# A change to a kernel

A Trainium2 kernel in Tile. Each change is traced through the code before it is run; then its result is given, and at the end why.

## The inputs

From the reference program:

~~~python
kernel_name = 'mk_adj_preln_d2_adj_256_fd6e89'
def setup_inputs(seed: int = 0):
    np.random.seed(seed)
    _w = jnp.asarray
    def _rec_inputs():
        import jax
        import jax.numpy as jnp
        _gk = jax.random.key(seed)
        x = -0.0002928 + 1 * jax.random.normal(jax.random.fold_in(_gk, 1), (16, 1024, 256), jnp.float32)
        _a = jax.random.bernoulli(jax.random.fold_in(_gk, 2), 0.0078125, (1024, 1024))
        _a = jnp.logical_or(_a, jnp.swapaxes(_a, -1, -2))
        _a = jnp.logical_or(_a, jnp.eye(1024, dtype=bool))
        _af = _a.astype(jnp.float32)
        _af = _af * jax.random.uniform(jax.random.fold_in(_gk, 3), (1024, 1024), jnp.float32, 0.05, 5.06092)
        adj = _af
        return x, adj
    x, adj = _rec_inputs()
    def _L0_gnn_setup():
        import jax, jax.numpy as jnp
        import numpy as np
        HEADS = 4
        key = jax.random.key(seed)
        k1, k2, k3 = jax.random.split(key, 3)
        B, N, C = (16, 1024, 256)
        x = jax.random.normal(k1, (B, N, C), dtype=jnp.float32)
        para = jnp.ones((1, C, 32, 32), dtype=jnp.float32)
        adj = jax.random.normal(k2, (N, N), dtype=jnp.float32)
        kv_w = jax.random.normal(k3, (C, 2 * C), dtype=jnp.float32) * 0.02
        return {'x': x, 'para': para, 'adj': adj, 'kv_w': kv_w}
    _L0_gnn_all = _L0_gnn_setup()
    _L0_gnn_in = {k: v for k, v in _L0_gnn_all.items() if k in ('para', 'kv_w', )}
    del _L0_gnn_all
    def _L1_gnn_setup():
        import jax, jax.numpy as jnp
        import numpy as np
        EPS = 1e-05
        def _batchnorm(x, gamma, beta):
            mu = jnp.mean(x, axis=0)
            var = jnp.var(x, axis=0)
            return (x - mu) * jax.lax.rsqrt(var + EPS) * gamma + beta
        key = jax.random.key(seed)
        ks = jax.random.split(key, 4)
        b, n, d, h, o = (32, 2048, 256, 512, 256)
        features = jax.random.normal(ks[0], (b, n, d), dtype=jnp.float32)
        A = jax.random.uniform(ks[1], (n, n), dtype=jnp.float32)
        lim1 = float(np.sqrt(6.0 / (d + h)))
        W1 = jax.random.uniform(ks[2], (h, d), minval=-lim1, maxval=lim1, dtype=jnp.float32)
        b1 = jnp.zeros((h,), jnp.float32)
        lim2 = float(np.sqrt(6.0 / (h + o)))
        W2 = jax.random.uniform(ks[3], (o, h), minval=-lim2, maxval=lim2, dtype=jnp.float32)
        b2 = jnp.zeros((o,), jnp.float32)
        g1 = jnp.ones((h,), jnp.float32)
        be1 = jnp.zeros((h,), jnp.float32)
        g2 = jnp.ones((o,), jnp.float32)
        be2 = jnp.zeros((o,), jnp.float32)
        return {'features': features, 'A': A, 'W1': W1, 'b1': b1, 'g1': g1, 'be1': be1, 'W2': W2, 'b2': b2, 'g2': g2, 'be2': be2}
    _L1_gnn_all = _L1_gnn_setup()
    _L1_gnn_in = {k: v for k, v in _L1_gnn_all.items() if k in ('W1', 'b1', 'g1', 'be1', 'W2', 'b2', 'g2', 'be2', )}
    del _L1_gnn_all
    return {
        "x": x,
        "adj": adj,
        "L0_gnn_para": _L0_gnn_in["para"],
        "L0_gnn_kv_w": _L0_gnn_in["kv_w"],
        "L1_gnn_W1": _L1_gnn_in["W1"],
        "L1_gnn_b1": _L1_gnn_in["b1"],
        "L1_gnn_g1": _L1_gnn_in["g1"],
        "L1_gnn_be1": _L1_gnn_in["be1"],
        "L1_gnn_W2": _L1_gnn_in["W2"],
        "L1_gnn_b2": _L1_gnn_in["b2"],
        "L1_gnn_g2": _L1_gnn_in["g2"],
        "L1_gnn_be2": _L1_gnn_in["be2"],
    }
~~~

## The kernel

This version passes the check below. Parts that the changes do not touch are left out, as marked.

~~~python
import math
from contextlib import ExitStack
import concourse.bass as bass
import concourse.tile as tile
from concourse import mybir
from concourse.bass import ts
from concourse.masks import make_identity
from concourse._compat import with_exitstack
F32 = mybir.dt.float32
AF = mybir.ActivationFunctionType
ALU = mybir.AluOpType
AX = mybir.AxisListType
PSUM = bass.MemoryType.PSUM
DRAM = bass.MemoryType.DRAM
P = 128
EPS = 1e-5
HEADS = 4
ENG = mybir.EngineType
I32 = mybir.dt.int32
AHEAD = 5
LIMIT = 1e18
@with_exitstack
# ... lines 23 to 39 left out
):
    nc = tc.nc
    B, N, C = x.shape
    HD = C // HEADS
    F1 = W1.shape[0]
    NC = N // P
    CC = C // P
    FC = F1 // P
    NH = N // 512
    TT = B * N // 512
    G = 4
    SCALE = (1.0 + 1e-06) / (math.sqrt(HD) + 1e-06)
    const = ctx.enter_context(tc.tile_pool(name="fconst", bufs=1))
    dram = ctx.enter_context(tc.tile_pool(name="fdram", bufs=1, space=DRAM))
    ps_s = ctx.enter_context(tc.tile_pool(name="fps_s", bufs=3, space=PSUM))
    ps_o = ctx.enter_context(tc.tile_pool(name="fps_o", bufs=1, space=PSUM))
    ps_t = ctx.enter_context(tc.tile_pool(name="fps_t", bufs=1, space=PSUM))
    x1_d = [dram.tile([N, C], F32, tag=f"fx1_{b}", name=f"fx1_{b}") for b in range(B)]
    z1_d = [dram.tile([P, FC, 512], F32, tag=f"fz1_{t}", name=f"fz1_{t}") for t in range(TT)]
    ident = const.tile([P, P], F32, tag="ident", name="f_ident")
    make_identity(nc, ident)
    ones = const.tile([P, 32], F32, tag="ones", name="f_ones")
    nc.vector.memset(ones, 1.0)
    mhalf = const.tile([P, NC], F32, tag="mhalf", name="f_mhalf")
    nc.vector.memset(mhalf, -0.5)
    def column(src, n, name):
        t = const.tile([P, n], F32, tag=name, name=f"f_{name}")
        nc.gpsimd.dma_start(t, src.rearrange("(f p) -> p f", p=P))
        return t
    b1_t, g1_t, be1_t = column(b1, FC, "b1"), column(g1, FC, "g1"), column(be1, FC, "be1")
    b2_t, g2_t, be2_t = column(b2, CC, "b2"), column(g2, CC, "g2"), column(be2, CC, "be2")
    lasting = ctx.enter_context(tc.tile_pool(name="flasting", bufs=1))
    LASTING = ["z"] * 6 + ["w2n", "w2T"]
    st1 = const.tile([P, FC, TT, 6], F32, tag="st1", name="f_st1")
    rec = const.tile([P, B, NC, HEADS], F32, tag="rec", name="f_rec")
    def batchnorm_affine(st, n, gamma, beta, name, offset=None):
        mv = const.tile([P, n, 2], F32, tag=f"{name}_mv", name=f"f_{name}_mv")
        for f in range(n):
            nc.vector.bn_aggr(mv[:, f, :], st[:, f, :, :].rearrange("p t s -> p (t s)"))
        var = const.tile([P, n], F32, tag=f"{name}_var", name=f"f_{name}_var")
        nc.vector.tensor_scalar_add(var, mv[:, :, 1], EPS)
        rstd = const.tile([P, n], F32, tag=f"{name}_rstd", name=f"f_{name}_rstd")
        nc.gpsimd.tensor_tensor(rstd, var, mhalf[:, :n], ALU.pow)
        s = const.tile([P, n], F32, tag=f"{name}_s", name=f"f_{name}_s")
# ... lines 84 to 86 left out
        ms = const.tile([P, n], F32, tag=f"{name}_ms", name=f"f_{name}_ms")
        nc.vector.tensor_mul(ms, mv[:, :, 0], s)
        t = const.tile([P, n], F32, tag=f"{name}_t", name=f"f_{name}_t")
        nc.vector.tensor_sub(t, beta, ms)
        return s, t
    with ExitStack() as stage:
        big = stage.enter_context(tc.tile_pool(name="fbig", bufs=1))
        two = stage.enter_context(tc.tile_pool(name="ftwo", bufs=2))
        w4 = stage.enter_context(tc.tile_pool(name="fw4", bufs=5))
        pp = stage.enter_context(tc.tile_pool(name="fpp", bufs=7))
        half = stage.enter_context(tc.tile_pool(name="fhalf", bufs=5))
        small = stage.enter_context(tc.tile_pool(name="fsmall", bufs=2))
        def load_x(b):
            xt = two.tile([P, NC, C], F32, tag="x", name=f"f_x_{b}")
            nc.sync.dma_start(xt, x[b].rearrange("(c p) d -> p c d", p=P))
            return xt
        xs = {0: load_x(0)}
        adj_t = []
        for c in range(NC):
            t = lasting.tile(
# ... lines 107 to 110 left out
        kvw_t = big.tile([P, CC, 2 * C], F32, tag="kvw", name="f_kvw")
# ... lines 112 to 114 left out
        class Norm:
            def __init__(self, xt, name, sums=None):
                self.xt, self.sums = xt, sums
                self.st = small.tile([P, NC, 6], F32, tag="ln_st", name=f"f_st_{name}")
                self.mv = small.tile([P, NC, 2], F32, tag="ln_mv", name=f"f_mv_{name}")
                self.var = small.tile([P, NC], F32, tag="ln_var", name=f"f_var_{name}")
                self.rstd = small.tile([P, NC], F32, tag="ln_rstd", name=f"f_rstd_{name}")
                self.shift = small.tile([P, NC], F32, tag="ln_shift", name=f"f_shift_{name}")
                self.h = None
                self.name = name
            def stats(self, c0, c1):
                for c in range(c0, c1):
                    nc.vector.bn_stats(self.st[:, c, :], self.xt[:, c, :])
                for c in range(c0, c1):
                    nc.vector.bn_aggr(self.mv[:, c, :], self.st[:, c, :])
            def invert(self):
                nc.vector.tensor_scalar_add(self.var, self.mv[:, :, 1], EPS)
                nc.gpsimd.tensor_tensor(self.rstd, self.var, mhalf, ALU.pow)
            def relu(self, c0, c1):
                if c0 == 0:
                    nc.vector.scalar_tensor_tensor(
                        self.shift, self.mv[:, :, 0], -1.0, self.rstd, ALU.mult, ALU.mult
                    )
                    self.h = two.tile([P, NC, C], F32, tag="h", name=f"f_h_{self.name}")
                for c in range(c0, c1):
                    nc.scalar.activation(
                        self.h[:, c, :],
                        self.xt[:, c, :],
                        AF.Relu,
                        bias=self.shift[:, c : c + 1],
                        scale=self.rstd[:, c : c + 1],
                        accum_out=None if self.sums is None else self.sums[:, c : c + 1],
                    )
        norms, hs, sums_of, cols, rows, ws = {}, {}, {}, {}, {}, {}
        def prepare_start(b):
            sums_of[b] = small.tile([P, NC], F32, tag="sums", name=f"f_sums_{b}")
            norms[b] = Norm(xs[b], f"a{b}", sums_of[b])
            norms[b].stats(0, NC)
            norms[b].invert()
        def prepare_end(b):
            norms[b].relu(0, NC)
            hs[b] = norms.pop(b).h
            cols[b] = small.tile([P, NC], F32, tag="col", name=f"f_col_{b}")
            nc.vector.tensor_scalar_mul(cols[b], sums_of[b], -0.5 / C)
        def prepare_row(b):
            row = big.tile([P, N], F32, tag="row", name=f"f_row_{b}")
            ps = ps_s.tile([P, NC, P], F32, tag="s", name=f"f_rps_{b}")
            for c in range(NC):
                nc.tensor.transpose(
                    ps[:, c, :], sums_of[b][:, c : c + 1].to_broadcast([P, P]), ident
                )
            nc.scalar.copy(row, ps.rearrange("p c q -> p (c q)"))
            rows[b] = row
        def weights(b, c):
            w = w4.tile([P, N], F32, tag="w4", name=f"f_w_{b}_{c}")
            nc.scalar.activation(
                w, rows[b], AF.Tanh, bias=cols[b][:, c : c + 1], scale=0.5 / C
            )
            bits = w.bitcast(I32)
            nc.vector.tensor_scalar(bits, bits, 0x7FFFFFFF, None, ALU.bitwise_and)
            nc.vector.scalar_tensor_tensor(w, w, 1.0, adj_t[c], ALU.subtract, ALU.mult)
            ws[b, c] = w
        def turn_h(b, d):
            ps = ps_s.tile([P, NC, P], F32, tag="s", name=f"f_hps_{b}_{d}")
            for c in range(NC):
                nc.tensor.transpose(ps[:, c, :], hs[b][:, c, ts(d, P)], ident)
            t = w4.tile([P, N], F32, tag="w4", name=f"f_hT_{b}_{d}")
            nc.vector.tensor_copy(t, ps.rearrange("p c q -> p (c q)"))
            return t
        def graph(b, between):
            gps = [ps_s.tile([P, N], F32, tag="s", name=f"f_gps_{b}_{d}") for d in range(CC)]
            hT = [None, None]
            for c in range(NC):
                for step in between.get(c, ()):
                    step()
                w = ws.pop((b, c))
                for d in range(CC):
                    for g in range(NH):
                        nc.tensor.matmul(
                            gps[d][:, ts(g, 512)],
                            hs[b][:, c, ts(d, P)],
                            w[:, ts(g, 512)],
                            start=(c == 0),
                            stop=(c == NC - 1),
                        )
                if c in (4, 6):
                    hT[(c - 4) // 2] = turn_h(b, (c - 4) // 2)
            for step in between.get(NC, ()):
                step()
            para_t = []
            for d in range(CC):
                t = w4.tile([P, N], F32, tag="w4", name=f"f_para_{b}_{d}")
                nc.sync.dma_start(t, para_v[:, d, :])
                para_t.append(t)
            kT = big.tile([P, CC, N], F32, tag="kT", name=f"f_kT_{b}")
            qT = big.tile([P, CC, N], F32, tag="qT", name=f"f_qT_{b}")
            v = big.tile([P, NC, C], F32, tag="v", name=f"f_v_{b}")
            for d in range(CC):
                ps = ps_s.tile([P, N], F32, tag="s", name=f"f_kps_{b}_{d}")
                for g in range(NH):
                    for e in range(CC):
                        nc.tensor.matmul(
                            ps[:, ts(g, 512)],
                            kvw_t[:, e, ts(d, P)],
                            hT[e][:, ts(g, 512)],
                            start=(e == 0),
                            stop=(e == CC - 1),
                        )
                nc.scalar.copy(kT[:, d, :], ps)
                nc.vector.tensor_mul(qT[:, d, :], gps[d], para_t[d])
                nc.scalar.activation(qT[:, d, :], qT[:, d, :], AF.Relu, scale=-SCALE)
            for c4 in range(0, NC, 4):
                ps = ps_s.tile([P, 4, C], F32, tag="s", name=f"f_vps_{b}_{c4}")
                for i in range(4):
                    for e in range(CC):
                        nc.tensor.matmul(
                            ps[:, i, :],
                            hT[e][:, ts(c4 + i, P)],
                            kvw_t[:, e, C : 2 * C],
                            start=(e == 0),
                            stop=(e == CC - 1),
                        )
                nc.scalar.copy(v[:, c4 : c4 + 4, :], ps)
            return qT, kT, v
        def attention(b, qT, kT, v, hooks):
# ... lines 240 to 242 left out
            def scores(i):
                s, m0 = groups[i]
                g, pair = steps[s]
                for m in range(m0, m0 + G):
                    ps = ps_s.tile([P, 2, 512], F32, tag="s", name=f"f_s_{b}_{s}_{m}")
# ... lines 248 to 256 left out
                    p = pp.tile([P, 2, 512], F32, tag="p", name=f"f_p_{b}_{s}_{m}")
                    nc.scalar.activation(p, ps, AF.Exp)
                    p_of[s, m] = p
                    if m == 1:
                        acc = pp.tile(
# ... lines 262 to 267 left out
            def values(i):
                s, m0 = groups[i]
                g, pair = steps[s]
                if m0 == 0:
                    o_of[s] = ps_o.tile([P, 512], F32, tag="o", name=f"f_o_{b}_{s}")
                for m in range(m0, m0 + G):
                    p = p_of.pop((s, m))
                    for e in range(2):
                        nc.tensor.matmul(
                            o_of[s][e * HD : (e + 1) * HD, :],
                            v[:, m, ts(2 * pair + e, HD)],
                            p[:, e, :],
                            start=(m == 0),
                            stop=(m == NC - 1),
                        )
                if m0 + G == NC:
                    oT = half.tile([P, 512], F32, tag="half", name=f"f_oT_{b}_{s}")
                    nc.scalar.copy(oT, o_of.pop(s))
                    oT_of[s] = oT
            def finish(g):
                xt = xs[b]
                kept = {}
                def denominators():
                    ps = ps_t.tile([P, 512], F32, tag="t", name=f"f_sps_{b}_{g}")
                    for pair in range(HEADS // 2):
                        acc = acc_of.pop(2 * g + pair)
                        for e in range(2):
                            hd = 2 * pair + e
                            nc.tensor.matmul(
                                ps[32 * hd : 32 * hd + 32, :],
                                ones,
                                acc[:, e, :],
                                start=True,
                                stop=True,
                            )
                    t = half.tile([P, 512], F32, tag="half", name=f"f_sums_{b}_{g}")
                    nc.scalar.copy(t, ps)
                    kept["sums"] = t
                def invert():
                    ps = ps_t.tile([P, 4, P], F32, tag="t", name=f"f_stps_{b}_{g}")
                    for j in range(4):
                        nc.tensor.transpose(ps[:, j, :], kept["sums"][:, ts(j, P)], ident)
                    nc.vector.reciprocal(
                        rec[:, b, 4 * g : 4 * g + 4, :],
                        ps.rearrange("p j (h r) -> p j h r", r=32)[:, :, :, 0],
                    )
                def add(j2):
                    c = 4 * g + j2
                    ps = ps_t.tile([P, 2, C], F32, tag="t", name=f"f_ops_{b}_{c}")
                    for j in range(2):
                        for pair in range(HEADS // 2):
                            nc.tensor.transpose(
                                ps[:, j, ts(pair, P)],
                                oT_of[2 * g + pair][:, ts(j2 + j, P)],
                                ident,
                            )
                    t = half.tile([P, 2 * HEADS, HD], F32, tag="half", name=f"f_att_{b}_{c}")
                    nc.vector.tensor_mul(
                        t,
                        ps.rearrange("p j (h d) -> p (j h) d", d=HD),
                        rec[:, b, c : c + 2, :]
                        .rearrange("p j h -> p (j h)")
                        .unsqueeze(2)
                        .to_broadcast([P, 2 * HEADS, HD]),
                    )
                    here = xt[:, c : c + 2, :].rearrange("p j c -> p (j c)")
                    nc.vector.tensor_add(here, here, t.rearrange("p h d -> p (h d)"))
                return [denominators, invert, lambda: add(0), lambda: add(2)]
            first = finish(0)
            for i in range(len(groups)):
                scores(i)
                for step in hooks.get(i, ()):
                    step()
                if i >= 5:
                    first[i - 4]()
                if i > 0:
                    values(i - 1)
                if i == 4:
                    first[0]()
            values(len(groups) - 1)
            return finish(1)
        def linear1(b, h1, between):
            for g in range(NH):
                ps = ps_s.tile([P, CC, 512], F32, tag="s", name=f"f_aps_{b}_{g}")
                for d in range(CC):
                    for m in range(NC):
                        nc.tensor.matmul(
                            ps[:, d, :],
                            h1[:, m, ts(d, P)],
                            ahatT[:, m, ts(g, 512)],
                            start=(m == 0),
                            stop=(m == NC - 1),
                        )
                aggT = w4.tile([P, CC, 512], F32, tag="w4", name=f"f_aggT_{b}_{g}")
                nc.vector.tensor_copy(aggT, ps)
                between[g](aggT)
        def linear1_out(b, g, aggT):
            t = NH * b + g
            for f2 in range(0, FC, 2):
                ps = ps_s.tile([P, 2, 512], F32, tag="s", name=f"f_zps_{t}_{f2}")
                z = w4.tile([P, 2, 512], F32, tag="w4", name=f"f_z1_{t}_{f2}")
                for i in range(2):
                    f = f2 + i
                    for d in range(CC):
                        nc.tensor.matmul(
                            ps[:, i, :],
                            w1T[:, d, ts(f, P)],
                            aggT[:, d, :],
                            start=(d == 0),
                            stop=(d == CC - 1),
                        )
                for i in range(2):
                    f = f2 + i
                    nc.scalar.activation(
                        z[:, i, :], ps[:, i, :], AF.Identity, bias=b1_t[:, f : f + 1]
                    )
                for i in range(2):
                    nc.vector.bn_stats(st1[:, f2 + i, t, :], z[:, i, :])
                nc.sync.dma_start(z1_d[t][:, f2 : f2 + 2, :], z)
        def linear1_all(b, h1, after_first=lambda: None, after_second=lambda: None):
            kept = {}
            def first(aggT):
                kept["agg"] = aggT
                after_first()
            def second(aggT):
                linear1_out(b, 0, kept["agg"])
                after_second()
                linear1_out(b, 1, aggT)
            linear1(b, h1, [first, second])
        def leave(b):
            nc.sync.dma_start(x1_d[b].rearrange("(c p) d -> p c d", p=P), xs[b])
        def arrive(b):
            if b < B:
                xs[b] = load_x(b)
        ahatT = big.tile([P, NC, N], F32, tag="ahatT", name="f_ahatT")
        deg = small.tile([P, NC], F32, tag="deg", name="f_deg", bufs=1)
        rsum = small.tile([P, NC], F32, tag="rsum", name="f_rsum", bufs=1)
        diag = small.tile([P, NC], F32, tag="diag", name="f_diag", bufs=1)
        dinv = small.tile([P, NC], F32, tag="dinv", name="f_dinv", bufs=1)
        drow = []
        def turn_adj(i, copy):
            ps = ps_s.tile([P, NC, P], F32, tag="s", name=f"f_adjps_{i}")
            for m in range(NC):
                nc.tensor.transpose(ps[:, m, :], adj_t[i][:, ts(m, P)], ident)
            copy(ahatT[:, :, ts(i, P)], ps)
        def unused(name):
            return pp.tile([P, N], F32, tag="p", name=f"f_unused_{name}")
        def row_sums(m):
            nc.scalar.activation(
                unused(f"r{m}"), adj_t[m], AF.Copy, accum_out=rsum[:, m : m + 1]
            )
        def column_sums(m):
            nc.scalar.activation(
                unused(f"c{m}"), ahatT[:, m, :], AF.Copy, accum_out=deg[:, m : m + 1]
            )
        def diagonal():
            on = unused("d").rearrange("p (m q) -> p m q", q=P)
            for m in range(NC):
                block = ahatT[:, m, ts(m, P)]
                nc.vector.tensor_add(block, block, ident)
                nc.vector.tensor_mul(on[:, m, :], block, ident)
            nc.vector.tensor_reduce(diag, on, AX.X, ALU.add)
        def roots():
            nc.vector.scalar_tensor_tensor(deg, rsum, 1.0, deg, ALU.add, ALU.add)
            nc.vector.tensor_sub(deg, deg, diag)
            nc.gpsimd.tensor_tensor(dinv, deg, mhalf, ALU.pow)
        def roots_row():
            t = pp.tile([P, N], F32, tag="p", name="f_drow")
            ps = ps_s.tile([P, NC, P], F32, tag="s", name="f_drowps")
            for c in range(NC):
                nc.tensor.transpose(ps[:, c, :], dinv[:, c : c + 1].to_broadcast([P, P]), ident)
            nc.scalar.copy(t, ps.rearrange("p c q -> p (c q)"))
            drow.append(t)
        def scale_adj(m):
            nc.vector.scalar_tensor_tensor(
                ahatT[:, m, :], ahatT[:, m, :], dinv[:, m : m + 1], drow[0], ALU.mult, ALU.mult
            )
        def turned(src, n, k, name):
            ps = ps_s.tile([P, k, n, P], F32, tag="s", name=f"f_{name}ps")
            for d in range(k):
                for f in range(n):
                    nc.tensor.transpose(ps[:, d, f, :], src[:, f, ts(d, P)], ident)
            return ps.rearrange("p d f q -> p (d f q)")
        with tc.manual_schedule(engines={ENG.PE, ENG.Activation, ENG.DVE, ENG.Pool}):
# ... lines 452 to 462 left out
            w1n = w4.tile([P, FC, C], F32, tag="w4", name="f_w1n")
            nc.sync.dma_start(w1n, W1.rearrange("(f p) d -> p f d", p=P))
            w1T = big.tile([P, CC, F1], F32, tag="w1T", name="f_w1T")
            def turn_w1():
                nc.scalar.copy(w1T.rearrange("p d f -> p (d f)"), turned(w1n, FC, CC, "w1"))
# ... lines 468 to 480 left out
            for b in range(B):
# ... lines 482 to 485 left out
                else:
                    w2n = lasting.tile([P, CC, F1], F32, tag="w2n", name="f_w2n")
                    nc.sync.dma_start(w2n, W2.rearrange("(c p) f -> p c f", p=P))
                left = attention(b, *qkv, hooks)
                def more(c):
                    return lambda: weights(b + 1, c)
                norm = Norm(xs[b], f"b{b}")
                between = {
                    0: [more(4), left[0], lambda: norm.stats(0, 4)],
                    1: [more(5), left[1]],
                    2: [left[2], more(6)],
                    3: [left[3], more(7), lambda: norm.stats(4, NC), norm.invert],
                    6: [lambda: norm.relu(0, 4)],
                    7: [lambda: norm.relu(4, NC)],
                    8: [lambda: leave(b), lambda: arrive(b + 2)],
                }
                if b == 0:
                    for m in range(NC):
                        between.setdefault(m // 2, []).append(lambda m=m: row_sums(m))
                        between[m // 2].append(lambda m=m: column_sums(m))
                    between[4] = [roots]
                    between[5] = [roots_row]
                    for m in range(NC):
                        between[5 + m // 4].append(lambda m=m: scale_adj(m))
                if b + 1 < B:
                    qkv = graph(b + 1, between)
                if b + 2 < B:
                    linear1_all(
                        b,
                        norm.h,
                        lambda: (prepare_start(b + 2), prepare_end(b + 2)),
                        lambda: prepare_row(b + 2),
                    )
                elif b + 1 < B:
                    kept_h = norm.h
                else:
                    w2T = lasting.tile([P, FC, C], F32, tag="w2T", name="f_w2T")
                    def first():
                        norm.stats(0, 4)
                        left[0]()
                        left[1]()
                    def second():
                        left[2]()
                        left[3]()
                        norm.stats(4, NC)
                        norm.invert()
                        nc.scalar.copy(
                            w2T.rearrange("p f c -> p (f c)"), turned(w2n, CC, FC, "w2")
                        )
                        norm.relu(0, NC)
                        leave(b)
                    linear1_all(b - 1, kept_h, first, second)
                    linear1_all(b, norm.h)
    with ExitStack() as stage:
        big = stage.enter_context(tc.tile_pool(name="fbig2", bufs=1))
        io = stage.enter_context(tc.tile_pool(name="fio", bufs=AHEAD))
        xts = {}
        def load_x1(b):
            xts[b] = io.tile([P, NC, C], F32, tag="x1", name=f"f_x1t_{b}")
            nc.sync.dma_start(xts[b], x1_d[b].rearrange("(p i) d -> p i d", i=NC))
        st2 = big.tile([P, CC, TT, 6], F32, tag="st2", name="f_st2")
        with tc.manual_schedule(engines={ENG.PE, ENG.Activation, ENG.DVE, ENG.Pool, ENG.SP}):
            s1, t1 = batchnorm_affine(st1, FC, g1_t, be1_t, "bn1")
            z2 = big.tile([P, CC, B, NC, P], F32, tag="z2", name="f_z2")
            every = rec.rearrange("p b c h -> p (b c h)")
            bad = const.tile([P, 4], F32, tag="bad", name="f_bad")
            nc.vector.tensor_reduce(bad[:, 0:1], every, AX.X, ALU.max)
            nc.vector.tensor_reduce(bad[:, 1:2], every, AX.X, ALU.min)
            nc.vector.tensor_scalar(bad[:, 2:3], bad[:, 0:1], LIMIT, None, ALU.is_gt)
            nc.vector.tensor_scalar(bad[:, 3:4], bad[:, 1:2], 1.0 / LIMIT, None, ALU.is_lt)
            nc.vector.tensor_add(bad[:, 2:3], bad[:, 2:3], bad[:, 3:4])
            ps = ps_t.tile([32, 1], F32, tag="t", name="f_badps")
            nc.tensor.matmul(ps, ones, bad[:, 2:3], start=True, stop=True)
            nc.vector.tensor_copy(flag, ps[0:1, :])
            for t in range(TT):
                zs = []
                for f2 in range(0, FC, 2):
                    z = lasting.tile([P, 2, 512], F32, tag="z", name=f"f_z_{t}_{f2}", bufs=6)
# ... lines 564 to 575 left out
                ps = ps_s.tile([P, CC, 512], F32, tag="s", name=f"f_z2ps_{t}")
# ... lines 577 to 595 left out
            for b in range(B):
# ... lines 597 to 607 left out
                for i0 in range(0, NC, 4):
                    ps = ps_s.tile([P, 4, C], F32, tag="s", name=f"f_outps_{b}_{i0}")
# ... lines 610 to 636 left out
):
    args = (x, adj, para, kv_w, W1, b1, g1, be1, W2, b2, g2, be2, out)
    pool = ctx.enter_context(tc.tile_pool(name="flag", bufs=1))
    flag = pool.tile([1, 1], I32, tag="flag", name="flag")
# ... lines 641 to 660 left out
):
    nc = tc.nc
    B, N, C = x.shape
    HD = C // HEADS
    F1 = W1.shape[0]
    NC = N // P
    CC = C // P
    FC = F1 // P
    NH = N // 512
    TT = B * N // 512
    SCALE = (1.0 + 1e-06) / (math.sqrt(HD) + 1e-06)
    const = ctx.enter_context(tc.tile_pool(name="const", bufs=1))
    dram = ctx.enter_context(tc.tile_pool(name="dram", bufs=1, space=DRAM))
    ps_s = ctx.enter_context(tc.tile_pool(name="ps_s", bufs=2, space=PSUM))
    ps_t = ctx.enter_context(tc.tile_pool(name="ps_t", bufs=2, space=PSUM))
    ps_o = ctx.enter_context(tc.tile_pool(name="ps_o", bufs=2, space=PSUM))
    x1_d = [dram.tile([P, NC, C], F32, tag=f"x1_{b}", name=f"x1_{b}") for b in range(B)]
    z1_d = [dram.tile([P, FC, 512], F32, tag=f"z1_{t}", name=f"z1_{t}") for t in range(TT)]
    ident = const.tile([P, P], F32, tag="ident", name="ident")
    make_identity(nc, ident)
    ones = const.tile([P, P], F32, tag="ones", name="ones")
    nc.vector.memset(ones, 1.0)
    mhalf = const.tile([P, NC], F32, tag="mhalf", name="mhalf")
    nc.vector.memset(mhalf, -0.5)
    def column(src, n, name):
        t = const.tile([P, n], F32, tag=name, name=name)
        nc.gpsimd.dma_start(t, src.rearrange("(f p) -> p f", p=P))
        return t
    b1_t, g1_t, be1_t = column(b1, FC, "b1"), column(g1, FC, "g1"), column(be1, FC, "be1")
    b2_t, g2_t, be2_t = column(b2, CC, "b2"), column(g2, CC, "g2"), column(be2, CC, "be2")
    st1 = const.tile([P, FC, TT, 6], F32, tag="st1", name="st1")
    def batchnorm_affine(st, n, gamma, beta, name):
        mv = const.tile([P, n, 2], F32, tag=f"{name}_mv", name=f"{name}_mv")
        for f in range(n):
            nc.vector.bn_aggr(mv[:, f, :], st[:, f, :, :].rearrange("p t s -> p (t s)"))
        var = const.tile([P, n], F32, tag=f"{name}_var", name=f"{name}_var")
        nc.vector.tensor_scalar_add(var, mv[:, :, 1], EPS)
        rstd = const.tile([P, n], F32, tag=f"{name}_rstd", name=f"{name}_rstd")
        nc.gpsimd.tensor_tensor(rstd, var, mhalf[:, :n], ALU.pow)
        s = const.tile([P, n], F32, tag=f"{name}_s", name=f"{name}_s")
        nc.vector.tensor_mul(s, rstd, gamma)
        ms = const.tile([P, n], F32, tag=f"{name}_ms", name=f"{name}_ms")
        nc.vector.tensor_mul(ms, mv[:, :, 0], s)
        t = const.tile([P, n], F32, tag=f"{name}_t", name=f"{name}_t")
        nc.vector.tensor_sub(t, beta, ms)
        return s, t
    with ExitStack() as stage:
        big = stage.enter_context(tc.tile_pool(name="big", bufs=1))
        two = stage.enter_context(tc.tile_pool(name="two", bufs=2))
        w4 = stage.enter_context(tc.tile_pool(name="w4", bufs=3))
        pp = stage.enter_context(tc.tile_pool(name="pp", bufs=8))
        ptp = stage.enter_context(tc.tile_pool(name="ptp", bufs=3))
        small = stage.enter_context(tc.tile_pool(name="small", bufs=3))
        def load_x(b):
            xt = two.tile([P, NC, C], F32, tag="x", name=f"x_{b}")
            nc.sync.dma_start(xt, x[b].rearrange("(c p) d -> p c d", p=P))
            return xt
        x_next = load_x(0)
        adj_t = big.tile([P, NC, N], F32, tag="adj", name="adj_t")
        for c in range(NC):
            nc.sync.dma_start(adj_t[:, c, :], adj[ts(c, P), :])
        kvw_t = big.tile([P, CC, 2 * C], F32, tag="kvw", name="kvw_t")
        nc.sync.dma_start(kvw_t, kv_w.rearrange("(c p) d -> p c d", p=P))
        para_t = big.tile([P, CC, N], F32, tag="para", name="para_t")
        nc.sync.dma_start(para_t, para.rearrange("o (c p) h w -> p (o c) (h w)", p=P))
        w1n = w4.tile([P, FC, C], F32, tag="w4", name="w1n")
        nc.sync.dma_start(w1n, W1.rearrange("(f p) d -> p f d", p=P))
        w1T = big.tile([P, CC, F1], F32, tag="w1T", name="w1T")
        for d in range(CC):
            ps = ps_t.tile([P, FC, P], F32, tag="t", name=f"w1ps_{d}")
# ... lines 731 to 733 left out
        def layernorm_relu(xt, name, sums=None):
            st = small.tile([P, NC, 6], F32, tag="ln_st", name=f"st_{name}")
            mv = small.tile([P, NC, 2], F32, tag="ln_mv", name=f"mv_{name}")
# ... lines 737 to 740 left out
            var = small.tile([P, NC], F32, tag="ln_var", name=f"var_{name}")
            nc.vector.tensor_scalar_add(var, mv[:, :, 1], EPS)
            rstd = small.tile([P, NC], F32, tag="ln_rstd", name=f"rstd_{name}")
            nc.gpsimd.tensor_tensor(rstd, var, mhalf, ALU.pow)
            shift = small.tile([P, NC], F32, tag="ln_shift", name=f"shift_{name}")
            nc.vector.scalar_tensor_tensor(shift, mv[:, :, 0], -1.0, rstd, ALU.mult, ALU.mult)
            h = two.tile([P, NC, C], F32, tag="h", name=f"h_{name}")
# ... lines 748 to 757 left out
        def prepare(b, xt):
            sums = small.tile([P, NC], F32, tag="sums", name=f"sums_{b}")
            h = layernorm_relu(xt, f"a{b}", sums)
            col = small.tile([P, NC], F32, tag="col", name=f"col_{b}")
            nc.vector.tensor_scalar_mul(col, sums, -0.5 / C)
            hT = big.tile([P, CC, N], F32, tag="hT", name=f"hT_{b}")
            for d in range(CC):
                for g in range(NH):
                    ps = ps_t.tile([P, 4, P], F32, tag="t", name=f"hps_{b}_{d}_{g}")
# ... lines 767 to 769 left out
            row = big.tile([P, N], F32, tag="row", name=f"row_{b}")
            for g in range(NH):
                ps = ps_t.tile([P, 512], F32, tag="t", name=f"rps_{b}_{g}")
# ... lines 773 to 778 left out
        def graph(b, h, hT, row, col):
            gps = [ps_s.tile([P, N], F32, tag="s", name=f"gps_{b}_{d}") for d in range(CC)]
            for c in range(NC):
                w = w4.tile([P, N], F32, tag="w4", name=f"w_{b}_{c}")
                nc.scalar.activation(w, row, AF.Tanh, bias=col[:, c : c + 1], scale=0.5 / C)
                nc.scalar.activation(w, w, AF.Abs)
                nc.vector.scalar_tensor_tensor(
                    w, w, 1.0, adj_t[:, c, :], ALU.subtract, ALU.mult
                )
                for d in range(CC):
                    for g in range(NH):
                        nc.tensor.matmul(
                            gps[d][:, ts(g, 512)],
                            h[:, c, ts(d, P)],
                            w[:, ts(g, 512)],
                            start=(c == 0),
                            stop=(c == NC - 1),
                        )
            kT = big.tile([P, CC, N], F32, tag="kT", name=f"kT_{b}")
            for d in range(CC):
                for g in range(NH):
                    ps = ps_t.tile([P, 512], F32, tag="t", name=f"kps_{b}_{d}_{g}")
                    for e in range(CC):
                        nc.tensor.matmul(
                            ps,
                            kvw_t[:, e, ts(d, P)],
                            hT[:, e, ts(g, 512)],
                            start=(e == 0),
                            stop=(e == CC - 1),
                        )
                    nc.scalar.copy(kT[:, d, ts(g, 512)], ps)
            qT = big.tile([P, CC, N], F32, tag="qT", name=f"qT_{b}")
            for d in range(CC):
                nc.vector.tensor_mul(qT[:, d, :], gps[d], para_t[:, d, :])
                nc.scalar.activation(qT[:, d, :], qT[:, d, :], AF.Relu, scale=-SCALE)
            v = big.tile([P, NC, C], F32, tag="v", name=f"v_{b}")
            for c in range(0, NC, 2):
                ps = ps_t.tile([P, 2, C], F32, tag="t", name=f"vps_{b}_{c}")
                for i in range(2):
                    for e in range(CC):
                        nc.tensor.matmul(
                            ps[:, i, :],
                            hT[:, e, ts(c + i, P)],
                            kvw_t[:, e, C : 2 * C],
                            start=(e == 0),
                            stop=(e == CC - 1),
                        )
                nc.scalar.copy(v[:, c : c + 2, :], ps)
            return qT, kT, v
        def scores(b, pair, quarter, j, qT, kT, group):
            c = 2 * quarter + j
            for e in range(2):
                rows = slice(e * HD, (e + 1) * HD)
                s = ps_s.tile([P, N], F32, tag="s", name=f"s_{b}_{pair}_{c}_{e}")
# ... lines 833 to 844 left out
                p = pp.tile([P, N], F32, tag="p", name=f"p_{b}_{pair}_{c}_{e}")
# ... lines 846 to 853 left out
        def turn(group, m):
            b, pair, quarter = group["id"]
            ps = ps_t.tile([P, 2, 2, P], F32, tag="t", name=f"tps_{b}_{pair}_{quarter}_{m}")
# ... lines 857 to 859 left out
            pt = ptp.tile([P, 2, 2 * P], F32, tag="pt", name=f"pt_{b}_{pair}_{quarter}_{m}")
# ... lines 861 to 866 left out
        def values(group, v, ms):
            b, pair, quarter = group["id"]
            if group["o"] is None:
                group["o"] = ps_o.tile([P, 2 * P], F32, tag="o", name=f"o_{b}_{pair}_{quarter}")
                group["pt"] = turn(group, 0)
            for m in ms:
                pt = group["pt"]
                if m + 1 < NC:
                    group["pt"] = turn(group, m + 1)
                for e in range(2):
                    nc.tensor.matmul(
                        group["o"][e * HD : (e + 1) * HD, :],
                        v[:, m, ts(2 * pair + e, HD)],
                        pt[:, e, :],
                        start=(m == 0),
                        stop=(m == NC - 1),
                    )
        def add_to_x(group, xt):
            b, pair, quarter = group["id"]
            oT = ptp.tile([P, 2 * P], F32, tag="oT", name=f"oT_{b}_{pair}_{quarter}", bufs=2)
            nc.scalar.copy(oT, group["o"])
            rec = small.tile([P, 4], F32, tag="rec", name=f"rec_{b}_{pair}_{quarter}")
            nc.vector.reciprocal(rec, group["sums"])
            ps = ps_o.tile([P, 2, P], F32, tag="o", name=f"ops_{b}_{pair}_{quarter}")
# ... lines 891 to 903 left out
        def linear1(b, h1):
            for g in range(NH):
                aggT = w4.tile([P, CC, 512], F32, tag="w4", name=f"aggT_{b}_{g}")
                for d in range(CC):
                    ps = ps_t.tile([P, 512], F32, tag="t", name=f"aps_{b}_{g}_{d}")
                    for m in range(NC):
                        nc.tensor.matmul(
                            ps,
                            h1[:, m, ts(d, P)],
                            ahatT[:, m, ts(g, 512)],
                            start=(m == 0),
                            stop=(m == NC - 1),
                        )
                    nc.vector.tensor_copy(aggT[:, d, :], ps)
                t = NH * b + g
                for f2 in range(0, FC, 2):
                    z = w4.tile([P, 2, 512], F32, tag="w4", name=f"z1_{t}_{f2}")
                    for i in range(2):
                        f = f2 + i
                        ps = ps_t.tile([P, 512], F32, tag="t", name=f"zps_{t}_{f}")
                        for d in range(CC):
                            nc.tensor.matmul(
                                ps,
                                w1T[:, d, ts(f, P)],
                                aggT[:, d, :],
                                start=(d == 0),
                                stop=(d == CC - 1),
                            )
                        nc.scalar.activation(z[:, i, :], ps, AF.Identity, bias=b1_t[:, f : f + 1])
                        nc.vector.bn_stats(st1[:, f, t, :], z[:, i, :])
                    nc.gpsimd.dma_start(z1_d[t][:, f2 : f2 + 2, :], z)
        ready = prepare(0, x_next)
        ahatT = big.tile([P, NC, N], F32, tag="ahatT", name="ahatT")
        deg = small.tile([P, NC], F32, tag="deg", name="deg", bufs=1)
        rsum = small.tile([P, NC], F32, tag="rsum", name="rsum", bufs=1)
        diag = small.tile([P, NC], F32, tag="diag", name="diag", bufs=1)
        for m in range(NC):
            for g in range(NH):
                ps = ps_t.tile([P, 4, P], F32, tag="t", name=f"adjps_{m}_{g}")
# ... lines 943 to 949 left out
            on = small.tile([P, P], F32, tag="on", name=f"on_{m}", bufs=1)
# ... lines 951 to 954 left out
        dinv = small.tile([P, NC], F32, tag="dinv", name="dinv", bufs=1)
        nc.gpsimd.tensor_tensor(dinv, deg, mhalf, ALU.pow)
        drow = w4.tile([P, N], F32, tag="w4", name="drow")
        for g in range(NH):
            ps = ps_t.tile([P, 4, P], F32, tag="t", name=f"drowps_{g}")
            for i in range(4):
                c = 4 * g + i
                on = small.tile([P, P], F32, tag="on", name=f"on2_{c}", bufs=1)
# ... lines 963 to 969 left out
        h1 = None
        for b in range(B):
# ... lines 972 to 979 left out
            for n, (pair, quarter) in enumerate(todo):
                group = {
                    "id": (b, pair, quarter),
                    "nmax": small.tile([P, 4], F32, tag="nmax", name=f"nmax_{b}_{n}"),
                    "sums": small.tile([P, 4], F32, tag="psum", name=f"psum_{b}_{n}"),
# ... lines 985 to 1002 left out
    with ExitStack() as stage:
        big = stage.enter_context(tc.tile_pool(name="big2", bufs=1))
        io = stage.enter_context(tc.tile_pool(name="io", bufs=3))
        w2n = big.tile([P, CC, F1], F32, tag="w2n", name="w2n")
        nc.sync.dma_start(w2n, W2.rearrange("(c p) f -> p c f", p=P))
        w2T = big.tile([P, FC, C], F32, tag="w2T", name="w2T")
        for f2 in range(0, FC, 2):
            ps = ps_t.tile([P, 2, CC, P], F32, tag="t", name=f"w2ps_{f2}")
# ... lines 1011 to 1017 left out
        st2 = big.tile([P, CC, TT, 6], F32, tag="st2", name="st2")
        s1, t1 = batchnorm_affine(st1, FC, g1_t, be1_t, "bn1")
        z2 = big.tile([P, CC, TT, 512], F32, tag="z2", name="z2")
        for t in range(TT):
            z = io.tile([P, FC, 512], F32, tag="z", name=f"z_{t}")
# ... lines 1023 to 1027 left out
            for c in range(CC):
                ps = ps_t.tile([P, 512], F32, tag="t", name=f"z2ps_{t}_{c}")
# ... lines 1030 to 1035 left out
        s2, t2 = batchnorm_affine(st2, CC, g2_t, be2_t, "bn2")
        for t in range(TT):
            b, g = divmod(t, NH)
            xt = io.tile([P, 4, C], F32, tag="x1", name=f"x1t_{t}")
# ... lines 1040 to 1048 left out
            ps = ps_s.tile([P, 4, C], F32, tag="s", name=f"outps_{t}")
# ... lines 1050 to 1056 left out
_INS = [
# ... lines 1058 to 1060 left out
_OUTS = [((16, 1024, 256), "float32")]
def kernel(**inputs):
# ... lines 1063 to 1069 left out
    for name in _INS:
        a = _np.ascontiguousarray(inputs[name])
        arrays[f"in_{name}_dram"] = a
        args.append(nc.dram_tensor(f"in_{name}_dram", a.shape, _mybir.dt.from_np(a.dtype), kind="ExternalInput").ap())
    for i, (shape, dtype) in enumerate(_OUTS):
        dt = _mybir.dt.from_np(_np.dtype(dtype))
        args.append(nc.dram_tensor(f"out_{i}_dram", shape, dt, kind="ExternalOutput").ap())
# ... lines 1077 to 1082 left out
~~~

## The check

Each version is built for the chip and then run in the instruction-level simulator with its race detector on. The run must end, and the outputs must be finite and agree with the reference within bounds. A version can fail by a data race, a semaphore race, a deadlock, NaN or inf, wrong values, a read of memory that it has not written, or a refusal by the build. The simulator fills memory that was never written with NaN and refuses most reads of bytes that still belong to an earlier tile. Tile gives a tile its slot at its first write; tiles of one tag take their slots in the order in which the code first writes them, while other ready work may be reordered; a deadlock over slots is found when the kernel is built. The race detector takes semaphore waits and drains, with what follows from them, as order. Queue order serves between TensorE's matmuls and transposes, except in the row-tile case below; on another engine it does not order a compute instruction's write after an earlier compute instruction's read, whatever the distance. It also counts as data races, when nothing orders them, two engines on one PSUM bank and 32-partition quadrant, reads included; two matmuls from different row tiles of one tiling mode into one bank and quadrant; and two Pool instructions in which different Q7 cores both read or both write the same 16 partitions, the cores being counted from each operand's start partition. A wait on an engine's compute instruction covers its earlier compute instructions. Most reads of SBUF or PSUM bytes last written under another tensor's name are refused, padding included.

## Change 1, to the kernel above

~~~diff
--- before.py
+++ after.py
@@ -55,6 +55,7 @@
     ps_o = ctx.enter_context(tc.tile_pool(name="fps_o", bufs=1, space=PSUM))
     ps_t = ctx.enter_context(tc.tile_pool(name="fps_t", bufs=1, space=PSUM))
     x1_d = [dram.tile([N, C], F32, tag=f"fx1_{b}", name=f"fx1_{b}") for b in range(B)]
+    t_d = [dram.tile([P, 4, 512], F32, tag=f"ft_{k}", name=f"ft_{k}") for k in range(3)]
     z1_d = [dram.tile([P, FC, 512], F32, tag=f"fz1_{t}", name=f"fz1_{t}") for t in range(TT)]
     ident = const.tile([P, P], F32, tag="ident", name="f_ident")
     make_identity(nc, ident)
@@ -346,21 +347,91 @@
                     first[0]()
             values(len(groups) - 1)
             return finish(1)
-        def linear1(b, h1, between):
-            for g in range(NH):
-                ps = ps_s.tile([P, CC, 512], F32, tag="s", name=f"f_aps_{b}_{g}")
-                for d in range(CC):
-                    for m in range(NC):
-                        nc.tensor.matmul(
-                            ps[:, d, :],
-                            h1[:, m, ts(d, P)],
-                            ahatT[:, m, ts(g, 512)],
-                            start=(m == 0),
-                            stop=(m == NC - 1),
-                        )
-                aggT = w4.tile([P, CC, 512], F32, tag="w4", name=f"f_aggT_{b}_{g}")
-                nc.vector.tensor_copy(aggT, ps)
-                between[g](aggT)
+        KH = NC // 2
+        def block(k, j):
+            return ahatT[:, KH * k : KH * (k + 1), ts(j, 512)]
+        def third_tiles(b, k):
+            return [
+                pp.tile([P, 2, 512], F32, tag="p", name=f"f_t{k}_{b}_{i}") for i in range(KH // 2)
+            ]
+        def make_thirds(b):
+            made = [third_tiles(b, k) for k in range(3)]
+            for i in range(KH // 2):
+                at = slice(2 * i, 2 * i + 2)
+                b11, b12 = block(0, 0)[:, at, :], block(0, 1)[:, at, :]
+                b21, b22 = block(1, 0)[:, at, :], block(1, 1)[:, at, :]
+                nc.vector.tensor_sub(made[1][i], b22, b12)
+                nc.vector.tensor_sub(b12, b12, b11)
+                nc.vector.tensor_sub(made[0][i], b22, b12)
+                nc.vector.tensor_sub(made[2][i], made[0][i], b21)
+            for k in range(3):
+                for i in range(KH // 2):
+                    nc.sync.dma_start(t_d[k][:, 2 * i : 2 * i + 2, :], made[k][i])
+            return made
+        def load_thirds(b):
+            made = [third_tiles(b, k) for k in range(3)]
+            for k in range(3):
+                for i in range(KH // 2):
+                    nc.sync.dma_start(made[k][i], t_d[k][:, 2 * i : 2 * i + 2, :])
+            return made
+        def linear1(b, h1, thirds, between):
+            def a(i, k):
+                return h1[:, KH * k : KH * (k + 1), ts(i, P)]
+            def pair_of_sums(n):
+                return pp.tile([P, 2, KH, P], F32, tag="acc", name=f"f_hs{n}_{b}", bufs=2)
+            s12, s34 = pair_of_sums(1), pair_of_sums(3)
+            s1, s2, s3, s4 = s12[:, 0], s12[:, 1], s34[:, 0], s34[:, 1]
+            nc.vector.tensor_add(s1, a(1, 0), a(1, 1))
+            nc.vector.tensor_sub(s2, s1, a(0, 0))
+            nc.vector.tensor_sub(s3, a(0, 0), a(1, 0))
+            nc.vector.tensor_sub(s4, a(0, 1), s2)
+            def product(ps, left, right):
+                for m in range(KH):
+                    nc.tensor.matmul(
+                        ps,
+                        left[:, m, :],
+                        right(m),
+                        start=(m == 0),
+                        stop=(m == KH - 1),
+                    )
+            def new(n):
+                return ps_s.tile([P, 512], F32, tag="s", name=f"f_aps{n}_{b}")
+            def resident(k, j):
+                return lambda m: block(k, j)[:, m, :]
+            def third(k):
+                return lambda m: thirds[k][m // 2][:, m % 2, :]
+            def kept(n):
+                return half.tile([P, 512], F32, tag="half", name=f"f_u{n}_{b}")
+            agg = [
+                w4.tile([P, CC, 512], F32, tag="w4", name=f"f_aggT_{b}_{g}") for g in range(NH)
+            ]
+            m1 = new(1)
+            product(m1, a(0, 0), resident(0, 0))
+            u1 = kept(1)
+            nc.scalar.copy(u1, m1)
+            m2 = new(2)
+            product(m2, a(0, 1), resident(1, 0))
+            nc.vector.tensor_add(agg[0][:, 0, :], u1, m2)
+            m6 = new(6)
+            product(m6, s2, third(0))
+            u2 = kept(2)
+            nc.vector.tensor_add(u2, u1, m6)
+            between[0](agg[0])
+            m7 = new(7)
+            product(m7, s3, third(1))
+            u3 = kept(3)
+            nc.vector.tensor_add(u3, u2, m7)
+            m5 = new(5)
+            product(m5, s1, resident(0, 1))
+            nc.vector.tensor_add(agg[1][:, 1, :], u3, m5)
+            nc.vector.tensor_add(u2, u2, m5)
+            m4 = new(4)
+            product(m4, a(1, 1), third(2))
+            nc.vector.tensor_sub(agg[0][:, 1, :], u3, m4)
+            m3 = new(3)
+            product(m3, s4, resident(1, 1))
+            nc.vector.tensor_add(agg[1][:, 0, :], u2, m3)
+            between[1](agg[1])
         def linear1_out(b, g, aggT):
             t = NH * b + g
             for f2 in range(0, FC, 2):
@@ -384,7 +455,7 @@
                 for i in range(2):
                     nc.vector.bn_stats(st1[:, f2 + i, t, :], z[:, i, :])
                 nc.sync.dma_start(z1_d[t][:, f2 : f2 + 2, :], z)
-        def linear1_all(b, h1, after_first=lambda: None, after_second=lambda: None):
+        def linear1_all(b, h1, thirds, after_first=lambda: None, after_second=lambda: None):
             kept = {}
             def first(aggT):
                 kept["agg"] = aggT
@@ -393,7 +464,7 @@
                 linear1_out(b, 0, kept["agg"])
                 after_second()
                 linear1_out(b, 1, aggT)
-            linear1(b, h1, [first, second])
+            linear1(b, h1, thirds, [first, second])
         def leave(b):
             nc.sync.dma_start(x1_d[b].rearrange("(c p) d -> p c d", p=P), xs[b])
         def arrive(b):
@@ -508,11 +579,16 @@
                     for m in range(NC):
                         between[5 + m // 4].append(lambda m=m: scale_adj(m))
                 if b + 1 < B:
+                    if 0 < b < B - 2:
+                        thirds = load_thirds(b)
                     qkv = graph(b + 1, between)
+                    if b == 0:
+                        thirds = make_thirds(b)
                 if b + 2 < B:
                     linear1_all(
                         b,
                         norm.h,
+                        thirds,
                         lambda: (prepare_start(b + 2), prepare_end(b + 2)),
                         lambda: prepare_row(b + 2),
                     )
@@ -522,7 +598,6 @@
                     w2T = lasting.tile([P, FC, C], F32, tag="w2T", name="f_w2T")
                     def first():
                         norm.stats(0, 4)
-                        left[0]()
                         left[1]()
                     def second():
                         left[2]()
@@ -534,8 +609,10 @@
                         )
                         norm.relu(0, NC)
                         leave(b)
-                    linear1_all(b - 1, kept_h, first, second)
-                    linear1_all(b, norm.h)
+                    left[0]()
+                    thirds = load_thirds(b)
+                    linear1_all(b - 1, kept_h, thirds, first, second)
+                    linear1_all(b, norm.h, thirds)
     with ExitStack() as stage:
         big = stage.enter_context(tc.tile_pool(name="fbig2", bufs=1))
         io = stage.enter_context(tc.tile_pool(name="fio", bufs=AHEAD))
~~~

### Trace

1. The hunks in order.
   - `t_d`: three DRAM tiles of [128, 4, 512] with tags `ft_0..2`.
   - `linear1`: rewritten as seven block products. It uses `ahatT` blocks, tags "p" (pool `fpp`, bufs 7), "acc" (bufs=2), "half" (bufs 5), "w4" (bufs 5) and "s" (PSUM, bufs 3). `make_thirds` changes `ahatT` in place; `load_thirds` reads `t_d`.
   - `linear1_all`: an extra argument `thirds`.
   - Main loop: `load_thirds(b)` for 0 < b < 14, and `make_thirds(0)` after `graph(1, ...)`.
   - Last trip: `left[0]()` moves out of `first` to before `load_thirds(15)`, which serves both `linear1_all` calls.

2. Is the algebra right? Let A_ik be `a(i, k)` and B_kj be `block(k, j)`, with KH = 4. S1 = A21+A22, S2 = S1−A11, S3 = A11−A21 and S4 = A12−S2. `make_thirds` gives `made[1]` = B22−B12, then B12 becomes T1 = B12−B11 in place, `made[0]` = B22−T1 and `made[2]` = `made[0]`−B21.
   - `agg[0][:, 0]` = P1+P2 = C11.
   - u2 = P1+S2·T2, and u3 = u2+S3·T3.
   - `agg[1][:, 1]` = u3+S1·T1 = C22, and `agg[0][:, 1]` = u3−A22·T4 = C21.
   - `agg[1][:, 0]` = u2+P5+S4·B22 = C12.
   
   Expanding C12: A11B11 + S2(B22−T1) + S1T1 + (A12−S2)B22 = A11B11 + A11T1 + A12B22 = A11B12 + A12B22. This agrees. `agg[j][:, i]` matches the old `aggT[:, d, :]` per g.

3. Is `ahatT` altered before its other readers finish, or twice? `column_sums` and `scale_adj` run at b = 0, and `diagonal` once before the loop over b. The last `scale_adj` calls sit in `between[5]` and `between[6]`, inside `graph(1)`. `make_thirds` follows in DVE program order and runs once. Later trips read B12's place only as `resident(0, 1)` in P5, where T1 is wanted. The in-place write follows a read of b12 by the `made[1]` instruction on the same engine. Queue order alone would not cover that, but both operands are `ahatT` accesses in one tile, and Tile's access history records write-after-read dependencies and generates their semaphores. T1 read by `made[0]` is a tracked read after write too.

4. Is `agg[0]` used half written? `between[0](agg[0])` calls `first`, which only stores it and runs `after_first`. `linear1_out(b, 0, kept["agg"])` is in `second`, called after the m4 line wrote `agg[0][:, 1, :]`. No read comes early.

5. Tag "p", seven slots.
   - Trip 0: the `unused` tiles and `f_drow` come first; drow's last reader is a `scale_adj` inside `graph(1)`. Six `made` tiles then fit. They are released after their stores and the matmuls of `linear1(0)`, all ahead of `attention(1)`.
   - Trip 7: attention's p tiles are consumed by `values(len(groups) - 1)`, then six loads take slots. `graph(8)` takes no "p" tile, since the `unused` hooks are under `if b == 0`. `linear1(7)` frees the six before `attention(8)`.
   - Trip 14: no load and no `linear1`.
   - Trip 15: one load, kept through two products; nothing after it in the stage asks for "p".
   
   No cycle appears.

6. Who writes `t_d` before it is read? `make_thirds(0)` stores i = 0, 1 of each k, covering 0:2 and 2:4 of four. The first `load_thirds` is at b = 1. One queue would not order the DRAM read after the write, because the Trainium skill's DMA page says two DMAs through one engine are unordered and a completion wait is needed. Tile tracks the DRAM tile `t_d[k]` and supplies that wait.

7. Tag "acc". [128, 2, 4, 128] fp32 is 4096 bytes per partition. The existing `acc` is read as `acc[:, e, :]` against 512 columns, so it is the same size. Its allocation line is left out, so its tag and bufs cannot be confirmed. If the tag is shared, the attention tiles for steps 2 and 3 are popped by `left[0]`, the denominators. In trips 0..14 that runs in `between[0]` of the graph, before `linear1`. In trip 15 the moved `left[0]()` precedes `linear1`, so two sums tiles can enter. s12's last reader is P5 and s34's is P3; the next attention or the second `linear1(15)` then reuses them. PE needs nothing behind that release.

8. Tag "half", five slots; trip 15 is the tight one. After `attention(15)` the oT tiles of steps 2 and 3 live, and `left[0]` adds the sums tile: three. `linear1(14)` adds u1 (four) and u2 (five). u2's write reads u1, so u1 is freed afterwards. `first` runs `left[1]`, whose transposes free the sums tile. u3 needs one of those two slots, and both releases are ahead of m7 in program order. Would a strict rotation collide with oT? Slots come from a pool of free ones, so u2 takes the fifth slot left by an already consumed `f_att`. In ordinary trips all `left` steps ran inside the graph, so three tiles fit easily.

9. Tag "s" and PSUM. A slot holds 4 KiB (two banks), three slots, plus the one-bank pools o and t: eight banks, unchanged. `new(n)` uses one bank, 512 fp32. m7 is the fourth product and waits for m1, whose reader is the Act copy. m5 has two DVE readers and is then free. `product` starts on m == 0 and stops on m == 3 with one group per tile, so no other group's clear touches it. The gps tiles were released by `graph`.

10. DVE and Act waits around `first` in the middle of `linear1`. The DVE order is u2, then `prepare_start` and `cols`, then u3. `prepare_start(b + 2)` waits for `arrive(b + 2)`, issued in `between[8]`. `prepare_end` waits on Pool and Act, whose work needs no later matmul. PE may fill "s" slots and stall until u3, but nothing in `prepare` needs PE. In trip 15, `left[1]` needs PE transposes that precede m7. Every edge points backwards in the code. The h slots are as earlier: `hs[b + 2]` replaces `hs[b + 1]`, which `graph(b + 1)` has finished reading, while `norm.h` stays for P4.

11. Tag "w4": agg[0], agg[1] and up to three z tiles, five in all. The previous `aggT` pair overlapped the same way. `agg[0]` is first written at m2 and `agg[1]` at m5; no z precedes them within that call.

12. Operand legality. DVE sums take [128, 4, 128] views of `h1` into `s12[:, 0]`. The adds with m2, m6, m7, m5, m4 and m3 have one PSUM input each, within the one-PSUM-input limit of the Trainium skill's PSUM page. No Pool instruction is added. `left[:, m, :]` is [128, 128] and the right side [128, 512].

13. Moved `left[0]`: it reads acc and ones, and writes `ps_t` and a half tile; `invert` reads it later in `first`. `norm.stats(0, 4)` covers chunks 0..3, which `finish(1)` (chunks 4..7) does not alter.

14. Precision: seven fp32 products with sums of a few terms add modest cancellation error. The check's bound is not printed, but fp32 rounding of this size is unlikely to reach it.

15. Weighing: no certain fault was found. The riskiest new access is u2 in trip 15, with all five half slots full; it is closed by `left[1]()` in `first` and by u2's own read of u1. The remaining doubt is the left-out `acc` allocation and the unprinted tolerance. The forecast is a pass.

Verdict before the run: it passes the check (chance of passing: 82 in 100).

### Result

The version passed the check. It also gave the right result on a Trainium2 chip.

## Why change 1 passed

A near version deadlocked:

~~~text
DeadlockException: Deadlock detected!
Tile f_z_3_0_10839 (needed by I-10840, InstDMACopy from kernel.py::639) is waiting for a slot of tag 'z' of pool 'flasting' (bufs=6); all of that tag's slots are held by f_z_0_0_10776, f_z_0_2_10778, f_z_1_0_10797, f_z_1_2_10799, f_z_2_0_10818, f_z_2_2_10820.
Tile f_hs1_14_10475 (needed by I-10477, InstTensorTensor from kernel.py::384) is waiting for a slot of tag 'acc' of pool 'fpp' (bufs=2); all of that tag's slots are held by f_acc_15_2_10294, f_acc_15_3_10374.
If the tiles on a line above must be live at the same time, raise bufs= for their tag or give some of them another tag.
  line 1152, in kernel: with _tile.TileContext(nc) as tc:
~~~

From that version to this one:

~~~diff
--- before.py
+++ after.py
@@ -386,5 +386,5 @@
             nc.vector.tensor_sub(s3, a(0, 0), a(1, 0))
             nc.vector.tensor_sub(s4, a(0, 1), s2)
-            def product(ps, left, right, first=True):
+            def product(ps, left, right):
                 for m in range(KH):
                     nc.tensor.matmul(
@@ -392,5 +392,5 @@
                         left[:, m, :],
                         right(m),
-                        start=(first and m == 0),
+                        start=(m == 0),
                         stop=(m == KH - 1),
                     )
@@ -417,4 +417,5 @@
             u2 = kept(2)
             nc.vector.tensor_add(u2, u1, m6)
+            between[0](agg[0])
             m7 = new(7)
             product(m7, s3, third(1))
@@ -424,10 +425,11 @@
             product(m5, s1, resident(0, 1))
             nc.vector.tensor_add(agg[1][:, 1, :], u3, m5)
-            between[0](agg[0])
+            nc.vector.tensor_add(u2, u2, m5)
             m4 = new(4)
             product(m4, a(1, 1), third(2))
             nc.vector.tensor_sub(agg[0][:, 1, :], u3, m4)
-            product(m5, s4, resident(1, 1), first=False)
-            nc.vector.tensor_add(agg[1][:, 0, :], u2, m5)
+            m3 = new(3)
+            product(m3, s4, resident(1, 1))
+            nc.vector.tensor_add(agg[1][:, 0, :], u2, m3)
             between[1](agg[1])
         def linear1_out(b, g, aggT):
@@ -597,5 +599,4 @@
                     def first():
                         norm.stats(0, 4)
-                        left[0]()
                         left[1]()
                     def second():
@@ -609,4 +610,5 @@
                         norm.relu(0, NC)
                         leave(b)
+                    left[0]()
                     thirds = load_thirds(b)
                     linear1_all(b - 1, kept_h, thirds, first, second)
~~~

The easiest place to break is trip 15, in tag "acc" of `fpp`, where `pair_of_sums` asks for two slots with `bufs=2`. After `attention(15)` both slots hold the accumulators of steps 2 and 3. Only `denominators`, which is `left[0]`, does `acc_of.pop(2 * g + pair)` and reads them last. Here `left[0]()` stands before `load_thirds(b)` and `linear1_all(b - 1, kept_h, thirds, first, second)`, so both slots can be released before `s12` and `s34` are first written.

The near version called `left[0]()` inside `first`, which `linear1` reaches only through `between[0](agg[0])`, after `s12` and `s34` and several products. Its message says exactly this: `f_hs1_14_10475` waits for tag 'acc', held by `f_acc_15_2_10294` and `f_acc_15_3_10374`. The tile needed the slot before the code that frees it. The 'z' line, a later-stage load, is likely a consequence.

In trips 0 to 13 `left[0]` sits in `between[0]` of `graph(b + 1, ...)`, ahead of `linear1_all`, so the order already holds there. The rule, a tile takes its slot at its first write and slots of one tag go in code order, comes from the check's text and the message, not from a skill page. Moving `between[0]` earlier alone would still leave it after `s12` (not run).

The trace in hindsight. Step 7 decided it: it put the moved `left[0]()` before `linear1` and saw that the accumulators leave "acc" there. It rested on a left-out line for the accumulators' tag and size; the near version's message confirms tag 'acc', pool 'fpp', bufs=2.

Step 15 is false in "it is closed by `left[1]()`", said of u2. u2 takes the fifth slot, so it needs none freed by `left[1]()`. In trip 15 two oT tiles, the sums tile, u1 and u2 make five of five; `left[1]()` and u2's read of u1 make room for u3. Step 15 also ranks this above "acc", where the near version broke.

Step 3 places the `diagonal` call, which is not printed. The result settles the tolerance doubt of step 14.

To carry over. When a change makes new code share a full slot tag, check in every trip, the last one included, that the last reader of the old tiles stands in the code before the new tiles' first write, or neither depends on that write nor stands on its engine behind work that does, even when that reader is hidden in a callback.
